# A change to a kernel

A Trainium2 kernel in raw Bass. Each change is traced through the code before it is run; then its result is given, and at the end why.

## The inputs

From the reference program:

~~~python
kernel_name = 'mk_seq_preln_d1_jaxref_r8_7dae99'
_drawn_inputs = setup_inputs
def setup_inputs(seed: int=0):
    np.random.seed(seed)
    _w = jnp.asarray
    def _L0_attn_setup():
        import jax, jax.numpy as jnp
        import numpy as np
        import math
        DIM_EMB = 128
        DIM_QK = 128
        DIM_V = 128
        NORM_FACT = 1.0 / math.sqrt(DIM_EMB)
        key = jax.random.key(seed)
        k0, k1, k2, k3 = jax.random.split(key, 4)
        x = jax.random.normal(k0, (4, 512, DIM_EMB), dtype=jnp.float32)
        s = 1.0 / math.sqrt(DIM_EMB)
        Wq = jax.random.uniform(k1, (DIM_QK, DIM_EMB), jnp.float32, -s, s)
        Wk = jax.random.uniform(k2, (DIM_QK, DIM_EMB), jnp.float32, -s, s)
        Wv = jax.random.uniform(k3, (DIM_V, DIM_EMB), jnp.float32, -s, s)
        return {'x': x, 'Wq': Wq, 'Wk': Wk, 'Wv': Wv}
    _L0_attn_in = _L0_attn_setup()
    def _L0_ffn_setup():
        import jax, jax.numpy as jnp
        import numpy as np
        B, S, D, E = (4, 256, 128, 8)
        H = 2 * D
        key = jax.random.key(seed)
        ks = jax.random.split(key, 7)
        s_d = 1.0 / np.sqrt(D)
        s_h = 1.0 / np.sqrt(H)
        return {'x': jax.random.normal(ks[0], (B, S, D), dtype=jnp.float32), 'w_router': jax.random.normal(ks[1], (D, E), dtype=jnp.float32) * s_d, 'b_router': jnp.zeros((E,), dtype=jnp.float32), 'w1': jax.random.normal(ks[2], (E, D, H), dtype=jnp.float32) * s_d, 'b1': jnp.zeros((E, H), dtype=jnp.float32), 'w2': jax.random.normal(ks[3], (E, H, D), dtype=jnp.float32) * s_h, 'b2': jnp.zeros((E, D), dtype=jnp.float32)}
    _L0_ffn_in = _L0_ffn_setup()
    _d = {'L0_attn_x': _L0_attn_in['x'], 'L0_attn_Wq': _L0_attn_in['Wq'], 'L0_attn_Wk': _L0_attn_in['Wk'], 'L0_attn_Wv': _L0_attn_in['Wv'], 'L0_ffn_w_router': _L0_ffn_in['w_router'], 'L0_ffn_b_router': _L0_ffn_in['b_router'], 'L0_ffn_w1': _L0_ffn_in['w1'], 'L0_ffn_b1': _L0_ffn_in['b1'], 'L0_ffn_w2': _L0_ffn_in['w2'], 'L0_ffn_b2': _L0_ffn_in['b2']}
    _x0 = _d['L0_attn_x']
    _d['L0_attn_x'] = jax.random.normal(jax.random.fold_in(jax.random.key(seed), 1), (4, 1024, 128), dtype=_x0.dtype)
    del _x0
    return _d
def setup_inputs(seed=0):
    import zlib
    import numpy as np
    out = dict(_drawn_inputs(seed))
    spreads = {'L0_ffn_b_router': (0.0, 0.1), 'L0_ffn_b1': (0.0, 0.305), 'L0_ffn_b2': (0.0, 0.1)}
    factors = {}
    for name, (base, spread) in spreads.items():
        noise = np.random.default_rng([zlib.crc32(name.encode()), seed]).standard_normal(out[name].shape)
        drawn = base * np.exp(spread * noise) if base else spread * noise
        out[name] = jnp.asarray(drawn.astype(out[name].dtype))
    for name, factor in factors.items():
        out[name] = (out[name] * factor).astype(out[name].dtype)
    return out
~~~

## The kernel

This version passes the check below. Parts that the changes do not touch are left out, as marked.

~~~python
from contextlib import ExitStack
import concourse.bass as bass
from concourse import mybir
F32 = mybir.dt.float32
F32R = mybir.dt.float32r
BF16 = mybir.dt.bfloat16
I32 = mybir.dt.int32
ACT = mybir.ActivationFunctionType
ALU = mybir.AluOpType
AX = mybir.AxisListType
P = 128
EPS = 1e-5
ROUTE_STEPS = 20
def build_layer(nc, x, Wq, Wk, Wv, w_router, b_router, w1, b1, w2, b2, out):
    B, N, D = x.shape
    E, _, H = w1.shape
    T = 4
    G = T * P
    GROUPS = B * N // G
    PER_BATCH = N // G
    KC = N // P
    HC = H // P
    NORM = float(D) ** -0.5
    BLOCKS = (B * N - E) // P + E
    ROW = 2 * D + 4
    C_PROB, C_TOKEN, C_EXPERT = 2 * D, 2 * D + 1, 2 * D + 2
    NO_TOKEN = 1 << 20
    RING = 8
    BLOCKS_PEELED = 2 * RING - 1
    assert (BLOCKS - BLOCKS_PEELED) % RING == 0
    assert D == P and PER_BATCH == 2 and KC == 2 * T
    x_rows = x.rearrange("b n d -> (b n) d")
    x_tiles = x_rows.rearrange("(t p) d -> p t d", p=P)
    out_rows = out.rearrange("b n d -> (b n) d")
    table = nc.dram_tensor("expert_rows", (BLOCKS * P, ROW), F32, kind="Internal").ap()
    table_blocks = table.rearrange("(n p) c -> n p c", p=P)
    with ExitStack() as ctx:
        def sb(name, shape, dt=F32):
            return ctx.enter_context(nc.sbuf_tensor(name, shape, dt))
        def sem(name):
            return ctx.enter_context(nc.semaphore(name))
        x_all = sb("x_all", [P, GROUPS * T, D])
        keysT = sb("keysT", [P, 2, B * N], F32R)
        values = sb("values", [P, KC, D])
        probs = sb("probs", [P, 2 * T * N])
        qT = sb("qT", [P, 2, 2, G], F32R)
        probsT = sb("probsT", [P, 2, G])
        xn = sb("xn", [P, 2, T, D])
        mixedT = sb("mixedT", [P, 2, G])
        pay = sb("pay", [P, 2, T, ROW])
        pay_i = pay[:, :, :, :].bitcast(I32)
        xn2T = sb("xn2T", [P, G])
        w1_sb = sb("w1_sb", [P, E, H])
        w2_sb = sb("w2_sb", [P, E, HC, D])
        b1_rep = sb("b1_rep", [P, E, H])
        b2_rep = sb("b2_rep", [P, E, D])
        wq_sb = sb("wq_sb", [P, D])
        wk_sb = sb("wk_sb", [P, D])
        wv_sb = sb("wv_sb", [P, D])
        wvT = sb("wvT", [P, D])
        m_hl = sb("m_hl", [P, 2, D], F32R)
        wr_sb = sb("wr_sb", [P, E])
        br_rep = sb("br_rep", [P, E])
        ident = sb("ident", [P, P])
        before_f = sb("before_f", [P, P])
        before = sb("before", [P, P], BF16)
        ones = sb("ones", [P, P], BF16)
        descend = sb("descend", [P, E])
        steps128 = sb("steps128", [P, T, E])
        tokens = sb("tokens", [P, GROUPS * T], I32)
        experts_of = sb("experts_of", [1, BLOCKS], I32)
        pad_rows = sb("pad_rows", [P, ROW])
        row_sum = sb("row_sum", [P, 2, T])
        weight = sb("weight", [P, 2, T])
        neg_max = sb("neg_max", [P, 2, T])
        stats1 = sb("stats1", [P, T, 6])
        mv1 = sb("mv1", [P, T, 2])
        rstd1 = sb("rstd1", [P, T])
        shift1 = sb("shift1", [P, T])
        stats2 = sb("stats2", [P, T, 6])
        mv2 = sb("mv2", [P, T, 2])
        minus_half = sb("minus_half", [P, T])
        rstd2 = sb("rstd2", [P, T])
        shift2 = sb("shift2", [P, T])
        logit = sb("logit", [P, T, E])
        logit_max = sb("logit_max", [P, T])
        below = sb("below", [P, T, E])
# ... lines 88 to 100 left out
        delta = sb("delta", [P, E])
        beyond = sb("beyond", [P, T, E])
        moved = sb("moved", [P, E])
        place = sb("place", [P, T, E])
        place1 = sb("place1", [P, T])
        position = sb("position", [P, 2, T], I32)
        def probs_tile(parity, j):
            at = (parity * T + j) * N
            return probs[:, at:at + N]
        at = [0]
        def carve(n):
            at[0] += n
            return probs[:, at[0] - n:at[0]]
        block_in = [carve(ROW) for _ in range(RING)]
        block_T = [carve(P) for _ in range(2)]
        block_token = [carve(1).bitcast(I32) for _ in range(RING)]
        hidden = [carve(H) for _ in range(2)]
        hiddenT = [carve(H) for _ in range(2)]
        block_y = [carve(D) for _ in range(2)]
        block_out = [carve(D) for _ in range(RING)]
        ps_s = [ctx.enter_context(nc.psum_tensor(f"ps_s{n}", [P, N], F32)) for n in range(2)]
        ps_t = [ctx.enter_context(nc.psum_tensor(f"ps_t{n}", [P, G], F32)) for n in range(2)]
        ps_u = ctx.enter_context(nc.psum_tensor("ps_u", [P, G], F32))
        ps_m = ctx.enter_context(nc.psum_tensor("ps_m", [P, G], F32))
        x_in = [sem(f"x_in{n}") for n in range(3)]
        qk_in = sem("qk_in")
        v_in = sem("v_in")
        router_in = sem("router_in")
        experts_in = sem("experts_in")
        consts = sem("consts")
        half_ready = sem("half_ready")
        passed = sem("passed")
        pads_ready = sem("pads_ready")
        ident_ready = sem("ident_ready")
        m_psum = sem("m_psum")
        m_hi = sem("m_hi")
        m_lo = sem("m_lo")
        wvT_psum = sem("wvT_psum")
        wvT_ready = sem("wvT_ready")
        ln1 = sem("ln1")
        scale1 = sem("scale1")
        xn_ready = sem("xn_ready")
        xT_psum = sem("xT_psum")
        xT_hi = sem("xT_hi")
        xT_lo = sem("xT_lo")
        q_psum = sem("q_psum")
        q_hi = sem("q_hi")
        q_lo = sem("q_lo")
        values_in = [sem(f"values_in{n}") for n in range(2)]
        s_psum = sem("s_psum")
        max_ready = sem("max_ready")
        exp_ready = sem("exp_ready")
        weight_ready = sem("weight_ready")
        pT_psum = sem("pT_psum")
        pT_copied = [sem(f"pT_copied{n}") for n in range(2)]
        mixed = sem("mixed")
        mixedT_ready = sem("mixedT_ready")
        att_psum = sem("att_psum")
        x1_ready = sem("x1_ready")
        ln2 = sem("ln2")
        scale2 = sem("scale2")
        xn2_ready = sem("xn2_ready")
        xn2T_psum = sem("xn2T_psum")
        xn2T_ready = sem("xn2T_ready")
        logit_psum = sem("logit_psum")
        pick = sem("pick")
        exps_ready = sem("exps_ready")
        prob_ready = sem("prob_ready")
        chosen_ready = sem("chosen_ready")
        counts_psum = sem("counts_psum")
        counts_ready = sem("counts_ready")
        numbered = sem("numbered")
        route = sem("route")
        rows_out = [sem(f"rows_out{n}") for n in range(2)]
        experts_known = sem("experts_known")
        b_in = [sem(f"b_in{n}") for n in range(RING)]
        b_x_psum = sem("b_x_psum")
        b_xT = sem("b_xT")
        b_token = sem("b_token")
        b_up = sem("b_up")
        b_hidden = sem("b_hidden")
        b_t_psum = sem("b_t_psum")
        b_relu = sem("b_relu")
        b_down = sem("b_down")
        b_biased = sem("b_biased")
        b_done = sem("b_done")
        b_out = [sem(f"b_out{n}") for n in range(RING)]
        def wait(eng, s, value):
            if not isinstance(value, int) or value > 0:
                eng.wait_ge(s, value)
        def apart(eng):
            eng.sem_inc(passed, 1)
        def parts(s, b):
            found = [2 * b + s + d for d in (0, -1, -2, 2, 1)]
            found = [v if not isinstance(v, int) or 0 <= v < GROUPS else None for v in found]
            return found
        def ps_att(r):
            return ps_s[0] if is_last(r) else ps_m
        def is_first(g):
            return isinstance(g, int) and g == 0
        def is_last(r):
            return isinstance(r, int) and r == GROUPS - 1
        LAST = GROUPS + 2
        LOOP_FROM, LOOP_TO = 1, (GROUPS - 2) // 2
        def pipeline(eng, step):
            for i in range(2 * LOOP_FROM):
                step(i % 2, i // 2)
            with eng.Fori(LOOP_FROM, LOOP_TO) as b:
                for s in range(2):
                    step(s, b)
            for i in range(2 * LOOP_TO, LAST):
                step(i % 2, i // 2)
        LN1_STEPS = 2 * T
        LN2_STEPS = 2 * T
        POSITION_STEP = 16
        PICK_STEPS = 6
        CONSTS = 4 + E + T + 1 + 3 + 1
        ps_in = lambda a: (ps_u, ps_m)[a % 2][:, 0:P]
        ps_up = lambda a: ps_s[a % 2][:, 0:H]
        ps_hidden = lambda a: ps_s[a % 2][:, G:G + H]
        ps_down = lambda a: ps_t[a % 2][:, 0:D]
        def number(a, n):
            return a + RING * n
        def uses(a, n):
            return a // RING + n
        def experts_from(engine, at, count):
            cells = experts_of[0:1, bass.ds(at, count)]
            return nc.values_load_multi_w_load_instructions(
                cells, engines=[engine], min_val=0, max_val=E - 1,
                skip_runtime_bounds_check_because="each is an index among E experts, or a padding row's 0")[1]
        def blocks(eng, step, engine=None):
            def rounds(first, last, n):
                at = max(first - 3, 0)
                known = engine and experts_from(engine, number(at, n), last - at)
                for a in range(first, last):
                    step(a, n, known and [known[max(a - d, 0) - at] for d in (3, 2, 1, 0)])
            rounds(0, RING, 0)
            rounds(RING, BLOCKS_PEELED, 0)
            with eng.Fori(0, (BLOCKS - BLOCKS_PEELED) // RING) as n:
                rounds(BLOCKS_PEELED, BLOCKS_PEELED + RING, n)
        block = ctx.enter_context(nc.Block())
        @block.sync
        def _(sp):
            sp.dma_start(x_all[:, 0:T, :], x_tiles[:, 0:T, :]).then_inc(x_in[0], 16)
            sp.dma_start(wq_sb[:, :], Wq).then_inc(qk_in, 16)
            sp.dma_start(wk_sb[:, :], Wk).then_inc(qk_in, 16)
            sp.dma_start(x_all[:, T:2 * T, :], x_tiles[:, T:2 * T, :]).then_inc(x_in[1], 16)
            sp.dma_start(wv_sb[:, :], Wv).then_inc(v_in, 16)
            sp.dma_start(wr_sb[:, :], w_router).then_inc(router_in, 16)
            sp.dma_start(br_rep[:, :], b_router.partition_broadcast(P)).then_inc(router_in, 16)
            sp.dma_start(x_all[:, 2 * T:, :], x_tiles[:, 2 * T:, :]).then_inc(x_in[2], 16)
            def load_values(b):
                for h in range(2):
                    sp.wait_ge(xn_ready, T * (2 * b + h + 1))
                    apart(sp)
                    wait(sp, mixed, KC * (2 * b - 1) + T * h + T)
                    apart(sp)
                    sp.dma_start(values[:, T * h:T * h + T, :], xn[:, h, :, :]).then_inc(values_in[h], 16)
            load_values(0)
            sp.dma_start(w1_sb[:, :, :], w1.rearrange("e d h -> d e h")).then_inc(experts_in, 16)
            for c in range(HC):
                sp.dma_start(w2_sb[:, :, c, :], w2[:, c * P:(c + 1) * P, :].rearrange("e p d -> p e d"))\
                  .then_inc(experts_in, 16)
            sp.dma_start(b1_rep[:, :, :], b1.partition_broadcast(P)).then_inc(experts_in, 16)
            sp.dma_start(b2_rep[:, :, :], b2.partition_broadcast(P)).then_inc(experts_in, 16)
            with sp.Fori(1, B) as b:
                load_values(b)
            for n in range(2):
                sp.wait_ge(rows_out[n], 16 + 16 * T * GROUPS // 2)
            sp.wait_ge(pT_psum, KC * GROUPS)
            first_rows = table_blocks[:, 0, C_EXPERT:C_EXPERT + 1].rearrange("n c -> c n")
            sp.dma_start(experts_of[0:1, :], first_rows.bitcast(I32),
                         allow_slow_non_contiguous=True).then_inc(experts_known, 16)
            def load_block(a, n, _):
                free = number(a, n) + 1 - RING
                wait(sp, b_done, free)
                apart(sp)
                wait(sp, b_token, free)
                apart(sp)
                rows = table_blocks[bass.ds(number(a, n), 1), :, :].rearrange("n p c -> p (n c)")
                sp.dma_start(block_in[a % RING], rows).then_inc(b_in[a % RING], 16)
            blocks(sp, load_block)
            for n in range(RING):
                sp.wait_ge(b_out[n], 16 * len(range(n, BLOCKS, RING)))
        @block.gpsimd
        def _(pool):
            pool.memset(ident[:, :], 0.0).then_inc(ident_ready, 1)
            pool.wait_ge(ident_ready, 1)
            pool.affine_select(out=ident[:, :], in_=ident[:, :], compare_op=ALU.not_equal, fill=1.0,
                               base=0, pattern=[[-1, P]], channel_multiplier=1).then_inc(ident_ready, 1)
            pool.memset(minus_half[:, :], -0.5).then_inc(half_ready, 1)
            pool.wait_ge(half_ready, 1)
            def rsqrt(mv, rstd, shift, step):
                count, base = step
                pool.tensor_scalar(rstd[:, :], mv[:, :, 1], EPS, None, ALU.add).then_inc(count, 1)
                pool.wait_ge(count, base + 1)
                pool.tensor_tensor(rstd[:, :], rstd[:, :], minus_half[:, :], ALU.pow).then_inc(count, 1)
                pool.wait_ge(count, base + 2)
                pool.tensor_tensor(shift[:, :], mv[:, :, 0], rstd[:, :], ALU.mult).then_inc(count, 1)
                pool.wait_ge(count, base + 3)
                apart(pool)
                pool.tensor_scalar(shift[:, :], shift[:, :], -1.0, None, ALU.mult).then_inc(count, 1)
            def scale_rows(k):
                pool.wait_ge(ln1, LN1_STEPS * k + LN1_STEPS)
                wait(pool, xn_ready, T * k)
                apart(pool)
                rsqrt(mv1, rstd1, shift1, (scale1, 4 * k))
            def scale_x1(r):
                pool.wait_ge(ln2, LN2_STEPS * r + LN2_STEPS)
                wait(pool, xn2_ready, T * r)
                apart(pool)
                rsqrt(mv2, rstd2, shift2, (scale2, 4 * r))
            for k in range(2):
                scale_rows(k)
            pool.memset(pad_rows[:, :], 0.0).then_inc(pads_ready, 1)
            pool.wait_ge(pads_ready, 1)
            pool.memset(pad_rows[:, C_TOKEN:C_TOKEN + 1].bitcast(I32), NO_TOKEN).then_inc(pads_ready, 1)
            pool.wait_ge(pads_ready, 2)
            table_columns = table.rearrange("(n p) c -> p n c", p=P)
            for n, (lo, hi) in enumerate(((0, BLOCKS // 2), (BLOCKS // 2, BLOCKS))):
                pool.dma_start(table_columns[:, lo:hi, :],
                             pad_rows[:, :].unsqueeze(1).to_broadcast([P, hi - lo, ROW])).then_inc(rows_out[n], 16)
            pool.memset(before_f[:, :], 1.0).then_inc(consts, 1)
            pool.wait_ge(consts, 1)
            pool.affine_select(out=before_f[:, :], in_=before_f[:, :], compare_op=ALU.is_gt, fill=0.0,
                               base=0, pattern=[[1, P]], channel_multiplier=-1).then_inc(consts, 1)
            pool.wait_ge(consts, 2)
            pool.tensor_copy(before[:, :], before_f[:, :]).then_inc(consts, 1)
            pool.memset(ones[:, :], 1.0).then_inc(consts, 1)
            for e in range(E):
                pool.memset(descend[:, e:e + 1], float(E - e)).then_inc(consts, 1)
            for j in range(T):
                pool.memset(steps128[:, j, :], float(P * j)).then_inc(consts, 1)
            pool.iota(tokens[:, :], pattern=[[P, GROUPS * T]], base=0, channel_multiplier=1).then_inc(consts, 1)
            for state in (cap, nxt, scan):
                pool.memset(state[:], 0.0).then_inc(consts, 1)
            pool.memset(pay[:, :, :, ROW - 1:ROW], 0.0).then_inc(consts, 1)
            pool.wait_ge(consts, CONSTS)
            def number_rows(r, s, b):
                wait(pool, rows_out[s], 16 + (b - 1) * 16 * T)
                apart(pool)
                pool.tensor_copy(pay_i[:, s, :, C_TOKEN], tokens[:, bass.ds(r * T, T)]).then_inc(numbered, 1)
                pool.wait_ge(pick, PICK_STEPS * r + 5)
                apart(pool)
                pool.tensor_scalar(pay_i[:, s, :, C_EXPERT], best_key[:, :], -1.0, float(E),
                                   ALU.mult, ALU.add).then_inc(numbered, 1)
            def scatter_rows(r, s):
                pool.wait_ge(route, ROUTE_STEPS * r + POSITION_STEP)
                apart(pool)
                pool.wait_ge(numbered, 2 * r + 2)
                pool.wait_ge(xn2_ready, T * r + T)
                pool.wait_ge(x1_ready, T * r + T)
                pool.wait_ge(prob_ready, 2 * r + 2)
                apart(pool)
                for j in range(T):
                    pool.indirect_dma_start(
                        out=table[:, :], out_offset=bass.IndirectOffsetOnAxis(ap=position[:, s, j:j + 1], axis=0),
                        in_=pay[:, s, j, :], in_offset=None,
                        bounds_check=BLOCKS * P - 1, oob_is_err=False).then_inc(rows_out[s], 16)
            def step(s, b):
                g, p, r, k, u = parts(s, b)
                if r is not None:
                    scale_x1(r)
                if k is not None:
                    scale_rows(k)
                if r is not None:
                    if is_last(r):
                        scatter_rows(r - 1, 1 - s)
                    number_rows(r, s, b)
                    if g is not None or p is None:
                        scatter_rows(r, s)
                elif s == 1:
                    for n in range(2):
                        pool.wait_ge(rows_out[n], 16)
            pipeline(pool, step)
            def scatter_block(a, n, _):
                pool.wait_ge(b_done, number(a, n) + 1)
                apart(pool)
                pool.wait_ge(b_token, number(a, n) + 1)
                apart(pool)
                pool.indirect_dma_start(
                    out=out_rows, in_=block_out[a % RING], in_offset=None,
                    out_offset=bass.IndirectOffsetOnAxis(
                        ap=block_token[a % RING], axis=0),
                    bounds_check=B * N - 1, oob_is_err=False).then_inc(b_out[a % RING], 16)
            blocks(pool, scatter_block)
        @block.vector
        def _(dve):
            tt = dve.tensor_tensor
            def stats(src, bn, mv, count, base, part):
                if part in (0, None):
                    for j in range(T):
                        dve.bn_stats(out=bn[:, j, :], in_=src(j)).then_inc(count, 1)
                if part in (1, None):
                    for j in range(T):
                        dve.wait_ge(count, base + j + 1)
                        apart(dve)
                        dve.bn_aggr(out=mv[:, j, :], in_=bn[:, j, :]).then_inc(count, 1)
            def stats1_of(k, s, part=None):
                if part in (0, None):
                    if isinstance(k, int) and k < 2:
                        dve.wait_ge(x_in[k], 16)
                    else:
                        dve.wait_ge(x_in[2], 16)
                    wait(dve, scale1, 4 * k)
                stats(lambda j: x_all[:, bass.ds(k * T + j, 1), :].rearrange("p a d -> p (a d)"),
                      stats1, mv1, ln1, LN1_STEPS * k, part)
            def xT_lo_of(k, ps=ps_m):
                dve.wait_ge(xT_hi, k + 1)
                cols = bass.ds(k * G, G)
                tt(keysT[:, 1, cols], ps[:, :], keysT[:, 0, cols].bitcast(F32), ALU.subtract).then_inc(xT_lo, 1)
            def q_lo_of(k, s):
                dve.wait_ge(q_hi, k + 1)
                tt(qT[:, s, 1, :], ps_m[:, :], qT[:, s, 0, :].bitcast(F32), ALU.subtract).then_inc(q_lo, 1)
            stats1_of(0, 0)
            dve.wait_ge(m_hi, 1)
            tt(m_hl[:, 1, :], ps_t[0][:, 0:D], m_hl[:, 0, :].bitcast(F32), ALU.subtract).then_inc(m_lo, 1)
            stats1_of(1, 1)
            xT_lo_of(0)
            q_lo_of(0, 0)
            xT_lo_of(1, ps_u)
            def step(s, b):
                g, p, r, k, u = parts(s, b)
                q = 1 - s
                def row_max(j):
                    if g is None:
                        return
                    dve.wait_ge(s_psum, T * g + j + 1)
                    wait(dve, exp_ready, T * (g - 2) + j + 1)
                    dve.tensor_reduce(out=neg_max[:, s, j:j + 1], in_=ps_s[j % 2][:, :], axis=AX.X,
                                      op=ALU.max, negate=True).then_inc(max_ready, 1)
                def evacuate(c):
                    if p is None:
                        return
                    dve.wait_ge(pT_psum, KC * p + c + 1)
                    wait(dve, mixed, KC * p + c - 1)
                    dve.tensor_copy(probsT[:, c % 2, :], ps_t[c % 2][:, :]).then_inc(pT_copied[c % 2], 1)
                def weights():
                    dve.wait_ge(exp_ready, T * p + T)
                    dve.reciprocal(weight[:, q, :], row_sum[:, q, :]).then_inc(weight_ready, 1)
                    dve.wait_ge(weight_ready, 2 * p + 1)
                    dve.tensor_scalar(weight[:, q, :], weight[:, q, :], NORM, None, ALU.mult)\
                       .then_inc(weight_ready, 1)
                def residual(j):
                    if j == 0:
                        dve.wait_ge(att_psum, r + 1)
                        dve.wait_ge(weight_ready, 2 * r + 2)
                        wait(dve, rows_out[s], 16 + (b - 1) * 16 * T)
                    dve.scalar_tensor_tensor(
                        pay[:, s, j, D:2 * D], ps_att(r)[:, j * D:(j + 1) * D], weight[:, s, j:j + 1],
                        x_all[:, bass.ds(r * T + j, 1), :].rearrange("p a d -> p (a d)"),
                        ALU.mult, ALU.add).then_inc(x1_ready, 1)
                def stats2_of(part):
                    if part == 0:
                        dve.wait_ge(x1_ready, T * r + T)
                        wait(dve, scale2, 4 * r)
                    stats(lambda j: pay[:, s, j, D:2 * D], stats2, mv2, ln2, LN2_STEPS * r, part)
# ... lines 458 to 485 left out
                    def did(ins):
                        ins.then_inc(route, 1)
                        last[0] += 1
                    def after(n):
                        dve.wait_ge(route, ROUTE_STEPS * r + n)
# ... lines 491 to 535 left out
                def probability():
                    dve.wait_ge(exps_ready, r + 1)
                    dve.reduce_sum(exp_sum[:, :], exps[:, :, :], axis=AX.X).then_inc(prob_ready, 1)
                    dve.wait_ge(prob_ready, 2 * r + 1)
                    dve.reciprocal(pay[:, s, :, C_PROB], exp_sum[:, :]).then_inc(prob_ready, 1)
# ... lines 541 to 557 left out
                if r is not None:
                    stats2_of(0)
                    stats2_of(1)
                if is_last(r):
                    for part in range(2):
                        place_rows(r - 1, q, part)
# ... lines 564 to 573 left out
                if r is not None:
                    probability()
                place_now = r is not None and not (g is None and p is not None)
                if place_now:
                    place_rows(r, s, 0)
# ... lines 579 to 584 left out
            def hidden_of(a, n, expert):
                t = number(a, n)
                dve.wait_ge(b_up, t + 1)
                wait(dve, b_t_psum, t - 1)
                tt(hidden[a % 2], ps_up(a), b1_rep[:, bass.ds(expert, 1), :].rearrange("p a h -> p (a h)"),
                   ALU.add).then_inc(b_hidden, 1)
            def output_of(a, n, expert):
                t = number(a, n)
                rows = block_in[a % RING]
                dve.wait_ge(b_down, t + 1)
                dve.wait_ge(b_in[a % RING], 16 * (uses(a, n) + 1))
                tt(block_y[a % 2], ps_down(a), b2_rep[:, bass.ds(expert, 1), :].rearrange("p a d -> p (a d)"),
                   ALU.add).then_inc(b_biased, 1)
                dve.wait_ge(b_biased, t + 1)
                wait(dve, b_out[a % RING], 16 * uses(a, n))
                dve.scalar_tensor_tensor(block_out[a % RING], block_y[a % 2], rows[:, C_PROB:C_PROB + 1],
                                         rows[:, D:2 * D], ALU.mult, ALU.add).then_inc(b_done, 1)
            dve.wait_ge(experts_known, 16)
            def block_step(a, n, experts):
                hidden_of(a, n, experts[3])
                if a > 2:
                    output_of(a - 3, n, experts[0])
# ... lines 607 to 611 left out
        def _(act):
            ln_apply = lambda dst, src, rstd, shift: act.activation(dst, src, ACT.Identity, bias=shift, scale=rstd)
            def norm1(k, s, batch):
                act.wait_ge(scale1, 4 * k + 4)
                wait(act, xT_psum, k - 1)
                wait(act, values_in[s], 16 * batch)
                for j in range(T):
                    ln_apply(xn[:, s, j, :], x_all[:, bass.ds(k * T + j, 1), :].rearrange("p a d -> p (a d)"),
                             rstd1[:, j:j + 1], shift1[:, j:j + 1]).then_inc(xn_ready, 1)
            def xT_hi_of(k, ps=ps_m):
                act.wait_ge(xT_psum, k + 1)
                act.copy(keysT[:, 0, bass.ds(k * G, G)], ps[:, :]).then_inc(xT_hi, 1)
            def q_hi_of(k, s):
                act.wait_ge(q_psum, k + 1)
                wait(act, s_psum, T * (k - 2) + T)
                act.copy(qT[:, s, 0, :], ps_m[:, :]).then_inc(q_hi, 1)
# ... lines 628 to 634 left out
            def step(s, b):
                g, p, r, k, u = parts(s, b)
                q = 1 - s
                def exponentials(j):
                    if g is None:
                        return
                    act.wait_ge(max_ready, T * g + j + 1)
                    if j == 0:
                        wait(act, pT_psum, KC * (g - 2) + KC)
                        wait(act, weight_ready, 2 * (g - 2) + 2)
                    act.activation(probs_tile(s, j), ps_s[j % 2][:, :], ACT.Exp, bias=neg_max[:, s, j:j + 1],
                                   accum_out=row_sum[:, s, j:j + 1]).then_inc(exp_ready, 1)
                def evacuate(c):
                    if p is None:
                        return
                    act.wait_ge(pT_psum, KC * p + c + 1)
                    wait(act, mixed, KC * p + c - 1)
                    act.copy(probsT[:, c % 2, :], ps_t[c % 2][:, :]).then_inc(pT_copied[c % 2], 1)
                def norm2():
                    act.wait_ge(scale2, 4 * r + 4)
                    wait(act, rows_out[s], 16 + (b - 1) * 16 * T)
                    for j in range(T):
                        ln_apply(pay[:, s, j, 0:D], pay[:, s, j, D:2 * D], rstd2[:, j:j + 1],
                                 shift2[:, j:j + 1]).then_inc(xn2_ready, 1)
                def mixed_out(v, parity):
                    act.wait_ge(mixed, KC * v + KC)
                    wait(act, att_psum, v)
                    act.copy(mixedT[:, parity, :], ps_u[:, :]).then_inc(mixedT_ready, 1)
                if r is not None and not is_last(r):
                    mixed_out(r, s)
                if is_first(g):
# ... lines 666 to 679 left out
                evacuate(3)
                evacuate(4)
                exponentials(1)
                if u is not None:
                    q_hi_of(u, q)
                if g is None:
                    evacuate(5)
                    evacuate(7)
                if r is not None:
                    norm2()
                if g is not None:
                    evacuate(5)
                elif p is not None:
                    mixed_out(p, q)
                if r is not None:
                    act.wait_ge(xn2T_psum, r + 1)
                    wait(act, logit_psum, r)
                    act.copy(xn2T[:, :], ps_m[:, :]).then_inc(xn2T_ready, 1)
                exponentials(2)
                if k is not None:
                    norm1(k, s, b + 1)
                if g is not None:
                    evacuate(7)
                if r is not None:
                    act.wait_ge(pick, PICK_STEPS * r + 3)
                    wait(act, prob_ready, 2 * r)
                    act.activation(exps[:, :, :], below[:, :, :], ACT.Exp).then_inc(exps_ready, 1)
                    act.wait_ge(counts_psum, r + 1)
                    wait(act, route, ROUTE_STEPS * r)
                    act.copy(counts[:, :, :], ps_m[:, 0:(T + 1) * E].rearrange("p (t e) -> p t e", e=E))\
                       .then_inc(counts_ready, 1)
                exponentials(3)
                if k is not None:
                    xT_hi_of(k)
            pipeline(act, step)
            def transposed(a, n):
                t = number(a, n)
                act.wait_ge(b_x_psum, t + 1)
                wait(act, b_up, t - 1)
                act.copy(block_T[a % 2], ps_in(a)).then_inc(b_xT, 1)
            def tokens_of(a, n):
                act.wait_ge(b_in[a % RING], 16 * (uses(a, n) + 1))
                wait(act, b_out[a % RING], 16 * uses(a, n))
                apart(act)
                act.copy(block_token[a % RING], block_in[a % RING][:, C_TOKEN:C_TOKEN + 1].bitcast(I32))\
                   .then_inc(b_token, 1)
            def relu(a, n):
                t = number(a, n)
                act.wait_ge(b_t_psum, t + 1)
                wait(act, b_down, t - 1)
                act.activation(hiddenT[a % 2], ps_hidden(a), ACT.Relu).then_inc(b_relu, 1)
            def block_step(a, n, _):
                transposed(a, n)
                if a > 1:
                    relu(a - 2, n)
                tokens_of(a, n)
            blocks(act, block_step)
            for a in (BLOCKS - 2, BLOCKS - 1):
                relu(a, 0)
        @block.tensor
        def _(pe):
            HI_LO = ((0, 0), (0, 1), (1, 0))
            def transpose_rows(k, s, ps=ps_m):
                pe.wait_ge(xn_ready, T * k + T)
                for j in range(T):
                    last = pe.transpose(ps[:, j * P:(j + 1) * P], xn[:, s, j, :], ident[:, :])
                last.then_inc(xT_psum, 1)
            def queries(k):
                pe.wait_ge(xT_lo, k + 1)
                for n, (wh, xh) in enumerate(HI_LO):
                    last = pe.matmul(ps_m[:, :], m_hl[:, wh, :], keysT[:, xh, bass.ds(k * G, G)],
                                     start=(n == 0), stop=(n == 2))
                last.then_inc(q_psum, 1)
            pe.wait_ge(qk_in, 32)
            pe.matmul(ps_t[0][:, 0:D], wq_sb[:, :], wk_sb[:, :], start=True, stop=True).then_inc(m_psum, 1)
            pe.wait_ge(ident_ready, 2)
            pe.wait_ge(v_in, 16)
            pe.transpose(ps_t[1][:, 0:D], wv_sb[:, :], ident[:, :]).then_inc(wvT_psum, 1)
            transpose_rows(0, 0)
            pe.wait_ge(m_lo, 1)
            queries(0)
            transpose_rows(1, 1, ps_u)
            def step(s, b):
                g, p, r, k, u = parts(s, b)
                q = 1 - s
                def logits(j):
                    if g is None:
                        return
                    if j == 0:
                        pe.wait_ge(q_lo, g + 1)
                        pe.wait_ge(xT_lo, PER_BATCH * (b + 1))
                    wait(pe, exp_ready, T * g + j - 1)
                    for n, (qh, kh) in enumerate(HI_LO):
                        for h in range(N // G):
                            last = pe.matmul(ps_s[j % 2][:, h * G:(h + 1) * G], qT[:, s, qh, j * P:(j + 1) * P],
                                             keysT[:, kh, bass.ds(b * N + h * G, G)],
                                             start=(n == 0), stop=(n == 2))
                    last.then_inc(s_psum, 1)
                def transposes(c):
                    if p is None:
                        return
                    if c == 0:
                        pe.wait_ge(exp_ready, T * p + T)
                    wait(pe, pT_copied[c % 2], T * p + c // 2)
                    for j in range(T):
                        last = pe.transpose(ps_t[c % 2][:, j * P:(j + 1) * P],
                                            probs_tile(q, j)[:, c * P:(c + 1) * P], ident[:, :])
                    last.then_inc(pT_psum, 1)
                def mix(c):
                    if p is None:
                        return
                    if c % T == 0:
                        pe.wait_ge(values_in[c // T], 16 * (b + 1 - q))
                    if c == 0:
                        wait(pe, mixedT_ready, p)
                    pe.wait_ge(pT_copied[c % 2], T * p + c // 2 + 1)
                    pe.matmul(ps_u[:, :], values[:, c, :], probsT[:, c % 2, :],
                              start=(c == 0), stop=(c == KC - 1)).then_inc(mixed, 1)
                def attend(v, parity):
                    pe.wait_ge(mixedT_ready, v + 1)
                    if is_last(v):
                        pe.wait_ge(exp_ready, T * GROUPS)
                    else:
                        wait(pe, counts_ready, v)
                        pe.wait_ge(xT_lo, k if k is not None else GROUPS)
                    for j in range(T):
                        last = pe.matmul(ps_att(v)[:, j * D:(j + 1) * D],
                                         mixedT[:, parity, j * P:(j + 1) * P], wvT[:, :],
                                         start=True, stop=True)
                    last.then_inc(att_psum, 1)
                def transpose_xn2():
                    pe.wait_ge(xn2_ready, T * r + T)
                    pe.wait_ge(x1_ready, T * r + T)
                    if is_last(r):
                        pe.wait_ge(counts_ready, r)
                    pe.wait_ge(q_lo, GROUPS if u is None else u + 1)
                    for j in range(T):
                        last = pe.transpose(ps_m[:, j * P:(j + 1) * P], pay[:, s, j, 0:D], ident[:, :])
                    last.then_inc(xn2T_psum, 1)
                def router():
                    pe.wait_ge(xn2T_ready, r + 1)
                    for j in range(T):
                        last = pe.matmul(ps_m[:, j * E:(j + 1) * E], xn2T[:, j * P:(j + 1) * P], wr_sb[:, :],
                                         start=True, stop=True)
                    last.then_inc(logit_psum, 1)
                def count():
                    pe.wait_ge(pick, PICK_STEPS * r + 1)
                    pe.wait_ge(chosen_ready, r + 1)
                    for j in range(T + 1):
                        out_j = ps_m[:, j * E:(j + 1) * E]
                        for i in range(min(j, T)):
                            last = pe.matmul(out_j, ones[:, :], chosen_b[:, i, :], start=(i == 0),
                                             stop=(j == T and i == T - 1))
                        if j < T:
                            last = pe.matmul(out_j, before[:, :], chosen_b[:, j, :], start=(j == 0), stop=True)
                    last.then_inc(counts_psum, 1)
# ... lines 836 to 850 left out
                mix(0)
                if r is not None and not is_last(r):
                    attend(r, s)
                transposes(2)
                mix(1)
                logits(1)
                transposes(3)
                mix(2)
                transposes(4)
                mix(3)
                if u is not None:
                    if r is not None:
                        pe.wait_ge(x1_ready, T * r + T)
                    queries(u)
                logits(2)
                transposes(5)
                mix(4)
                if g is None and p is not None:
                    transposes(6)
                    mix(5)
                    transposes(7)
                    mix(6)
                    mix(7)
                    transpose_xn2()
                    attend(p, q)
                    router()
                    count()
                    return
                if r is not None:
                    transpose_xn2()
                transposes(6)
                mix(5)
                if r is not None:
                    router()
                logits(3)
                transposes(7)
                if r is not None:
                    count()
                mix(6)
                if k is not None:
                    if r is not None:
                        pe.wait_ge(counts_ready, r + 1)
                    pe.wait_ge(q_lo, u + 1)
                    transpose_rows(k, s)
                mix(7)
            pipeline(pe, step)
            pe.wait_ge(experts_in, 16 * (3 + HC))
            pe.wait_ge(counts_ready, GROUPS)
            def transpose_block(a, n):
                pe.wait_ge(b_in[a % RING], 16 * (uses(a, n) + 1))
                wait(pe, b_xT, number(a, n) - 1)
                pe.transpose(ps_in(a), block_in[a % RING][:, 0:D], ident[:, :]).then_inc(b_x_psum, 1)
            def up(a, n, expert):
                t = number(a, n)
                pe.wait_ge(b_xT, t + 1)
                wait(pe, b_hidden, t - 1)
                pe.matmul(ps_up(a), block_T[a % 2], w1_sb[:, bass.ds(expert, 1), :].rearrange("p a h -> p (a h)"),
                          start=True, stop=True).then_inc(b_up, 1)
            def transpose_hidden(a, n):
                t = number(a, n)
                pe.wait_ge(b_hidden, t + 1)
                wait(pe, b_relu, t - 1)
                for c in range(HC):
                    last = pe.transpose(ps_hidden(a)[:, c * P:(c + 1) * P], hidden[a % 2][:, c * P:(c + 1) * P],
                                        ident[:, :])
                last.then_inc(b_t_psum, 1)
            def down(a, n, expert):
                t = number(a, n)
                pe.wait_ge(b_relu, t + 1)
                wait(pe, b_biased, t - 1)
                for c in range(HC):
                    last = pe.matmul(ps_down(a), hiddenT[a % 2][:, c * P:(c + 1) * P],
                                     w2_sb[:, bass.ds(expert, 1), c, :].rearrange("p a d -> p (a d)"),
                                     start=(c == 0), stop=(c == HC - 1))
                last.then_inc(b_down, 1)
            pe.wait_ge(experts_known, 16)
            def block_step(a, n, experts):
                transpose_block(a, n)
                if a > 1:
                    transpose_hidden(a - 2, n)
                if a > 2:
                    down(a - 3, n, experts[0])
                up(a, n, experts[3])
            blocks(pe, block_step, mybir.EngineType.PE)
            last = BLOCKS - 1
            experts = experts_from(mybir.EngineType.PE, last - 2, 3)
            transpose_hidden(last - 1, 0)
            down(last - 2, 0, experts[0])
            transpose_hidden(last, 0)
            down(last - 1, 0, experts[1])
            down(last, 0, experts[2])
_INS = ['L0_attn_x', 'L0_attn_Wq', 'L0_attn_Wk', 'L0_attn_Wv', 'L0_ffn_w_router', 'L0_ffn_b_router',
        'L0_ffn_w1', 'L0_ffn_b1', 'L0_ffn_w2', 'L0_ffn_b2']
def kernel(**inputs):
    import numpy as _np
    import concourse.bacc as _bacc
    from concourse import mybir as _mybir
    from concourse.bass_utils import run_bass_kernel_spmd as _run
    nc = _bacc.Bacc("TRN2", target_bir_lowering=False, num_devices=1)
    arrays, args = {}, []
    for name in _INS:
        a = _np.ascontiguousarray(inputs[name])
        arrays[f"in_{name}"] = a
        args.append(nc.dram_tensor(f"in_{name}", a.shape, _mybir.dt.from_np(a.dtype), kind="ExternalInput").ap())
    shape = inputs['L0_attn_x'].shape
    out = nc.dram_tensor("out", shape, _mybir.dt.from_np(_np.dtype("float32")), kind="ExternalOutput").ap()
    build_layer(nc, *args, out)
    r = _run(nc, [arrays], core_ids=[0])
    return r.results[0]["out"]
~~~

## The check

Each version is built for the chip and then run in the instruction-level simulator with its race detector on. The run must end, and the outputs must be finite and agree with the reference within bounds. A version can fail by a data race, a semaphore race, a deadlock, NaN or inf, wrong values, a read of memory that it has not written, or a refusal by the build. The simulator fills memory that was never written with NaN and refuses most reads of bytes that still belong to an earlier tile.

## Change 1, to the kernel above

~~~diff
--- before.py
+++ after.py
@@ -11,6 +11,7 @@
 P = 128
 EPS = 1e-5
 ROUTE_STEPS = 20
+WARM_START, WARM_NORM, WARM_SPLIT, WARM_TABLE = 14, 24, 14, 22
 def build_layer(nc, x, Wq, Wk, Wv, w_router, b_router, w1, b1, w2, b2, out):
     B, N, D = x.shape
     E, _, H = w1.shape
@@ -238,6 +239,7 @@
             rounds(RING, BLOCKS_PEELED, 0)
             with eng.Fori(0, (BLOCKS - BLOCKS_PEELED) // RING) as n:
                 rounds(BLOCKS_PEELED, BLOCKS_PEELED + RING, n)
+        WARM_AT = H
         block = ctx.enter_context(nc.Block())
         @block.sync
         def _(sp):
@@ -750,15 +752,22 @@
                     last = pe.matmul(ps_m[:, :], m_hl[:, wh, :], keysT[:, xh, bass.ds(k * G, G)],
                                      start=(n == 0), stop=(n == 2))
                 last.then_inc(q_psum, 1)
+            def keep_warm(count):
+                for _ in range(count):
+                    pe.transpose(ps_s[1][:, WARM_AT:WARM_AT + P], ident[:, :], ident[:, :])
+            pe.wait_ge(ident_ready, 2)
+            keep_warm(WARM_START)
             pe.wait_ge(qk_in, 32)
             pe.matmul(ps_t[0][:, 0:D], wq_sb[:, :], wk_sb[:, :], start=True, stop=True).then_inc(m_psum, 1)
-            pe.wait_ge(ident_ready, 2)
             pe.wait_ge(v_in, 16)
             pe.transpose(ps_t[1][:, 0:D], wv_sb[:, :], ident[:, :]).then_inc(wvT_psum, 1)
+            keep_warm(WARM_NORM)
             transpose_rows(0, 0)
+            keep_warm(WARM_SPLIT)
             pe.wait_ge(m_lo, 1)
             queries(0)
             transpose_rows(1, 1, ps_u)
+            keep_warm(WARM_SPLIT)
             def step(s, b):
                 g, p, r, k, u = parts(s, b)
                 q = 1 - s
@@ -923,6 +932,8 @@
                                      w2_sb[:, bass.ds(expert, 1), c, :].rearrange("p a d -> p (a d)"),
                                      start=(c == 0), stop=(c == HC - 1))
                 last.then_inc(b_down, 1)
+            pe.wait_ge(rows_out[1], 16 + 16 * T * GROUPS // 2 - 32)
+            keep_warm(WARM_TABLE)
             pe.wait_ge(experts_known, 16)
             def block_step(a, n, experts):
                 transpose_block(a, n)
~~~

### Trace

1. The diff in order.
 - Four counts are added: WARM_START 14, WARM_NORM 24, WARM_SPLIT 14, WARM_TABLE 22.
 - `WARM_AT = H`, which is 256.
 - TensorE start-up: `keep_warm` transposes `ident` into `ps_s[1][:, 256:384]` without an increment. `pe.wait_ge(ident_ready, 2)` moves above the `qk_in` wait, and four bursts are placed.
 - TensorE before the expert blocks: a new wait on `rows_out[1]`, then 22 more transposes.

2. Sizes: B=4, N=1024, G=512, so GROUPS=8; H=256. `ps_s[1]` is [128, 1024] fp32, 4 KiB, two banks. Columns 256:384 are bytes 1024 to 1535 of its first bank, so each output stays in one bank. Input and output are fp32, SBUF to PSUM, which is legal for a transpose. No new memory is allocated.

3. Is `ident` written before the first burst reads it? GpSimd increments `ident_ready` after the memset and again after `affine_select`, with a wait between. The moved wait asks for 2, so both are complete. GpSimd waits for nothing from TensorE before these, so the earlier position makes no cycle. The `qk_in` and `v_in` waits remain before their operands.

4. Do the start-up bursts (14, 24, 14, 14) meet another user of `ps_s[1]`? The printed start-up work uses `ps_t[0]`, `ps_t[1]`, `ps_m` and `ps_u`. VectorE and ScalarE first touch `ps_s[1]` in `row_max(1)` and `exponentials(1)`, behind `s_psum` of 2 and `max_ready` of 2. `logits(1)` follows the bursts on TensorE, and the Trainium skill states that matmuls start and complete in program order. Its first matmul in each bank has `start=(n == 0)`, so the old bits and values do not survive into the sum. Closed by that flag and the `s_psum` wait.

5. Does the late burst hit a live `ps_s[1]`? The last readers are `row_max(3)` and `exponentials(3)` of group 7. `attend(7)` waits `exp_ready >= T * GROUPS`, 32, and the exponentials follow `max_ready`, so both engines are finished. The last attention output is in `ps_s[0]`. Afterwards block 1 writes `ps_up(1)`, columns 0:256 of the same bank, later on TensorE with `start=True`; VectorE reads it only after `b_up` of 2. No bank conflict is found.

6. Can the new wait hang? The threshold is 16 + 16*4*8//2 - 32 = 240. `rows_out[1]` receives 16 from the padding fill and 64 for each of groups 1, 3, 5, 7: 80, 144, 208, 272. At step i=9, s=1, b=4, r=7, with g and p None, so `scatter_rows(7, 1)` is issued. TensorE has done its group 7 work before the wait, including its `counts_ready >= 8`. The value 240 is reached.

7. Which increments meet 240? `number_rows(7, 1, 4)` first waits `16 + (b - 1) * 16 * T` = 208, so groups 1, 3 and 5 have landed. Then four `indirect_dma_start` calls are issued with no wait between them, each with `.then_inc(rows_out[s], 16)`. 240 is 208 + 32, the amount of two of the four. Does the queue settle which two? The Trainium skill says that nothing orders DMAs across the 16 engines, and that with two DMAs in flight sharing a semaphore an intermediate count can be made of early completions of a later one. So scatters 0 and 1, or 0 and 2, or pieces of all four, can meet this wait. Nothing in the code narrows it.

8. Do the other waits on this semaphore share that shape? For r=1, 3, 5, 7 the thresholds are 16, 80, 144, 208, all totals of everything issued; the final wait on `sp` is 272. Each is a full count. The ring semaphores `b_in[n]` and `b_out[n]` likewise are waited at whole uses of a slot. The 240 wait alone stops inside a batch.

9. Does the ambiguity harm data? The burst reads only `ident`, and the table's real consumers are behind 272. Values would stay right, yet the wait is still one that different increments can satisfy, which the check counts as a failure.

10. Weighing: bursts, banks and `ident` close. The partial wait at 240 among four unordered scatters is present on every run. The remaining doubt is whether the detector treats transfers of one queue as ordered, or overlooks a wait that protects no data. The forecast is a semaphore race on `rows_out[1]`.

Verdict before the run: it fails with a semaphore race (chance of passing: 15 in 100).

### Result

The version failed with a semaphore race.

~~~text
SemaphoreRace: PE (I-4420) waits for semaphore $154 rows_out1 >= 240, which can be met by Pool (I-711) (incremented it to 224), Pool (I-714) (incremented it to 240) and also by Pool (I-717) (incremented it to 256), Pool (I-720) (incremented it to 272): on hardware the wait may pass after either.
~~~

## Trying a fix

Step 7 found this: PE's wait for `rows_out1 >= 240` counts Pool I-711 and I-714 (224, 240), while I-717 and I-720 (256, 272) are unordered with them. The repair needs a full total; 272 covers all four and still places the burst before `experts_known`.

~~~diff
--- before.py
+++ after.py
@@ -933,5 +933,5 @@
                                      start=(c == 0), stop=(c == HC - 1))
                 last.then_inc(b_down, 1)
-            pe.wait_ge(rows_out[1], 16 + 16 * T * GROUPS // 2 - 32)
+            pe.wait_ge(rows_out[1], 16 + 16 * T * GROUPS // 2)
             keep_warm(WARM_TABLE)
             pe.wait_ge(experts_known, 16)
~~~

The threshold becomes 272, everything ever added to `rows_out[1]`, so no uncounted increment remains. The last four scatters depend only on group 7 work that TensorE has issued before this wait, and `sp` already waits for the same total, so no deadlock is expected. All four bursts stay. The remaining risk is a fault in a burst's PSUM use that the first message hid; steps 4 and 5 hold against that. Chance of passing: 92 in 100.

The patched version passed the check.

The run confirms that a full total ends the ambiguity and hangs nothing in the simulator; the patched version was not run on a chip. The patch cures the fault, giving up the burst's start amid the last four scatters. A threshold of 208, already waited for by `number_rows`, would be another full total with an earlier start. "All four bursts stay" is false: `keep_warm` is called five times, four at start-up and one before the blocks.

## Why change 1 failed

The deciding rule is from the Trainium skill's page on DMA: each engine taking part adds its own share to the semaphore, so a partial count does not tell which of the transfers in flight has landed. Before the change, each printed wait on `rows_out` asked for a full total of what had been issued.

A chip would not get wrong data from this wait: the burst reads only `ident` and writes `ps_s[1]`, whose last readers are covered by the `exp_ready` wait, and the table's readers follow the full total. Only the burst's timing would vary (not run on a chip).

The trace in hindsight. Step 7 decided it. The result settles the doubt of step 10: the detector does not treat the four transfers as ordered, and it reports a wait that protects no data. The patched version, with only the threshold replaced, passed, which agrees with steps 3 to 5 that the bursts and `ident` close in the simulator. Step 4 covered only printed start-up lines. The trace named no second fault, and the run showed none.

To carry over. When a change adds a wait on a semaphore that several unordered DMAs increment, compare its threshold with the total issued up to a point where all have been waited for; a value inside a batch of unordered increments is a semaphore race even if the wait only paces dummy work.
